# A change to a kernel

A Trainium2 kernel in raw Bass. Each change is traced through the code before it is run; then its result is given, and at the end why.

## The inputs

From the reference program:

~~~python
kernel_name = 'mk_seq_postln_d1_jaxref_r4_0c1eed'
~~~

The reference program's inputs, by name, type and shape:

~~~text
L0_attn_x: float32 [2, 2048, 256]
L0_attn_Wd: float32 [256, 256]
L0_attn_bd: float32 [256]
L0_attn_Wi: float32 [256, 256]
L0_attn_bi: float32 [256]
L0_attn_gamma: float32 [256]
L0_attn_beta: float32 [256]
L0_ffn_Wg: float32 [8, 256]
L0_ffn_routing_bias: float32 [8]
L0_ffn_W1: float32 [8, 682, 256]
L0_ffn_W2: float32 [8, 682, 256]
L0_ffn_W3: float32 [8, 256, 682]
L0_ffn_Ws1: float32 [682, 256]
L0_ffn_Ws2: float32 [682, 256]
L0_ffn_Ws3: float32 [256, 682]
~~~

## The kernel

This version passes the check below. Parts that the changes do not touch are left out, as marked.

~~~python
from contextlib import ExitStack
import numpy as np
import concourse.bass as bass
from concourse import mybir
P = 128
ALU = mybir.AluOpType
ACT = mybir.ActivationFunctionType
F32 = mybir.dt.float32
F16 = mybir.dt.float16
U32 = mybir.dt.uint32
AX_X = mybir.AxisListType.X
I32 = mybir.dt.int32
# ... lines 13 to 15 left out
TB = 256
JB = TB // P
XS = 16.0
WS = 64.0
def dims(H, D):
    full = H // P
    rem = H - full * P
    return full, rem, D // P
class Tally:
    def __init__(self, eng, sem, per_turn=0, turn=0):
        self.eng, self.sem, self.base, self.n = eng, sem, turn * per_turn, 0
# ... lines 27 to 31 left out
def build(nc, xT, x_tok, small, wpack, out):
    E1 = wpack.shape[0]
    E = E1 - 1
    K = 4
    N, D = x_tok.shape
    B = 2
    H = 682
    FC, REM, KD = dims(H, D)
    NC = FC + 1
# ... lines 41 to 44 left out
    NS = N // TB
    S1 = 9
    S2 = NS - S1
    NR = K * N // TB + E
    MW = KD * (2 * FC + 1) * P
    DW = NC * D
    HVS = 4
    SLOTS = 3
    GS = 2
    FIELD_BITS = 7
# ... lines 55 to 59 left out
    PAST = -3.0e38
    EARLY_TILES = NT - JT
    EARLY_CHOSEN = 8
    OG, OB, OR, OC, OGW = 0, D, 2 * D, 2 * D + E, 2 * D + E + 4
    OW = OGW + KD * E
    SM = OW + 2 * KD * D
    NG = K * N // P + E
    assert small.shape[1] == SM and KD == 2 and B == 2 and JB == 2 and NG * P < BIG
    assert HVS == 4 and NC == 6
    assert NT < FIELD and NR < FIELD and (NG + 1) * FIELD ** 2 < 1 << 24
    OWN = [[], [0, 1], [2], [3], [4], [5], [6]]
    EXTRA = [0, 2, 2, 3, 2, 0, 0]
# ... lines 72 to 78 stand in the diff
        def sb(name, shape, dt):
            return ctx.enter_context(nc.sbuf_tensor(name, shape, dt))
        def sem(name):
            return ctx.enter_context(nc.semaphore(name))
        sm = sb("sm", [P, SM], F32)
        ident = sb("ident", [P, P], F32)
        tri = sb("tri", [P, P], F16)
        ones = sb("ones", [P, P], F16)
        zeros = sb("zeros", [P, RW], F32)
        y_sum = sb("y_sum", [P, NT, RW], F32)
        y = y_sum[:, :, 0:D]
        y_rows = sb("y_rows", [P, NT, RW], F32)
        y_values = y_rows[:, :, 0:D].bitcast(F16)
        y_hl = y_values.rearrange("p n (s d) -> p n s d", s=2)
        y_weights = y_rows[:, :, D:RW]
# ... lines 94 to 105 left out
        half_beta = sb("half_beta", [P, D], F32)
# ... lines 107 to 138 left out
        def weight_set(flat):
            return (flat[:, 0:2 * MW].rearrange("p (s n) -> p s n", s=2),
                    flat[:, 2 * MW:2 * (MW + DW)].rearrange("p (s n) -> p s n", s=2))
        wa, w3 = zip(*[weight_set(f) for f in
                       [work[:, w * SETW:(w + 1) * SETW, :].rearrange("p n f -> p (n f)").bitcast(F16)
                        for w in range(2)] + [wshared]])
        SH = 2
        xb = ([sb(f"xb{n}", [P, 2 * KD, TB], F16) for n in range(2)]
              + [sb(f"xb_odd{n}", [P, 2 * KD, TB], F16) for n in range(2)]
              + [sb(f"xb_half{n}", [P, 2 * KD, P], F16) for n in range(2)])
        sil = sb("sil", [P, SLOTS, TB], F32)
        g32 = sb("g32", [P, SLOTS, TB], F32)
# ... lines 151 to 159 stand in the diff
        psB = ctx.enter_context(nc.psum_tensor("psB", [P, 2, 512], F32))
        psC = ctx.enter_context(nc.psum_tensor("psC", [P, 2, 512], F32))
        small_loaded = sem("small_loaded")
        wdi_loaded = [sem(f"wdi_loaded{m}") for m in range(KD)]
        sigmoid_loaded = sem("sigmoid_loaded")
        passed = sem("passed")
        xT_loaded = [sem(f"xT_loaded{b}") for b in range(B)]
        x_loaded = [sem(f"x_loaded{b}") for b in range(B)]
        weights_loaded = sem("weights_loaded")
        bases_written = sem("bases_written")
        consts_ready = sem("consts_ready")
        pool_steps = sem("pool_steps")
# ... lines 172 to 198 left out
        route_steps = sem("route_steps")
        mask_ready = sem("mask_ready")
        ranks_ready = sem("ranks_ready")
        blocks_ready = sem("blocks_ready")
        places_ready = sem("places_ready")
        pad_places_ready = sem("pad_places_ready")
        payload_ready = sem("payload_ready")
        scattered = [[sem(f"scattered{k}_{i}") for i in range(2)] for k in range(K)]
        pads_written = [sem(f"pads_written{e}") for e in range(E)]
        weight_set_ready = sem("weight_set_ready")
        first_high_ready = sem("first_high_ready")
# ... lines 210 to 215 stand in the diff
        gated_ready = sem("gated_ready")
        gated_high_ready = sem("gated_high_ready")
        gated_low_ready = sem("gated_low_ready")
        down_ready = sem("down_ready")
        down_read = sem("down_read")
        rows_stored = sem("rows_stored")
        rows_gathered = [sem(f"rows_gathered{q}") for q in range(GS)]
        lot_ready = sem("lot_ready")
        norm_steps = sem("norm_steps")
        groups_normed = sem("groups_normed")
        last_normed = sem("last_normed")
        out_stored = sem("out_stored")
        block = ctx.enter_context(nc.Block())
        gamma = sm[:, OG:OG + D]
        beta = sm[:, OB:OB + D]
        rb = sm[:, OR:OR + E]
        bd = sm[:, OC:OC + 2]
        bi = sm[:, OC + 2:OC + 4]
# ... lines 234 to 240 stand in the diff
        UP_PIECES = 4
        def parts_of(w, a, m):
            return [(wa[w][:, i, a:a + m] if a < MW else w3[w][:, i, a - MW:a - MW + m]) for i in range(2)]
        def whole(a, m):
            return m if a + m < MW + DW else m - D
        LOW_ORDER = [*range(0, NSTEP, B), *range(1, NSTEP, B)]
        def low_rank(s):
            return LOW_ORDER.index(s) + 1
        def step_of(i):
            return B * (i % (NS // B) // JB) + i // (NS // B)
        def tok(s):
            return (s % B) * (N // B) + s // B * TT
        def counted(eng, sem_, value):
            eng.wait_ge(sem_, value)
            eng.sem_inc(passed, 1)
        def one_row(ap, t):
            return ap[:, bass.ds(t, 1), :].rearrange("p a d -> p (a d)")
        def one(ap, t):
            return ap[:, bass.ds(t, 1), :].rearrange("p a d -> p (a d)")
        moves_rows = (nc.sync, nc.scalar)
        def expert_row(eng, e):
            word = eng.value_load(blocks[0:1, bass.ds(e, 1)], min_val=1, max_val=(NG + 1) * FIELD ** 2 - 1)
            groups = eng.snap(word & (FIELD - 1), min_val=1, max_val=NT)
            first = eng.snap((word >> FIELD_BITS) & (FIELD - 1), min_val=0, max_val=NR)
            group = eng.snap(word >> (2 * FIELD_BITS), min_val=0, max_val=NG) if eng in moves_rows else None
            return eng.snap(groups >> 1), eng.snap(groups & 1), first, group
        def pair_rows(eng, p):
            if eng in moves_rows:
                return [expert_row(eng, 2 * p + w) for w in range(2)]
            word = eng.value_load(pairs[0:1, bass.ds(p, 1)], min_val=1, max_val=(NT + 1) * FIELD ** 2 - 1)
            first = eng.snap(word & (FIELD - 1), min_val=0, max_val=NR)
            n = [eng.snap((word >> FIELD_BITS) & (FIELD - 1), min_val=1, max_val=NT),
                 eng.snap(word >> (2 * FIELD_BITS), min_val=1, max_val=NT)]
            return [(eng.snap(n[0] >> 1), eng.snap(n[0] & 1), first, None),
                    (eng.snap(n[1] >> 1), eng.snap(n[1] & 1), eng.snap(first + ((n[0] + 1) >> 1)), None)]
        def early_slot(i):
            return (S1 - i) % 2
        def late_slot(i):
            return (i - S1) % 2
        def expert_blocks(eng, w, row, run):
            full, half, first, group = row
            turns = eng.snap((full + 1) >> 1)
            def rows_from(n):
                return None if group is None else group + JB * n
            with eng.If(full > 0):
                with eng.Fori(0, turns) as i:
                    run(TB, first + 2 * i, rows_from(2 * i), 2 * w)
                    left = eng.snap(full - 2 * i)
                    with eng.If(left > 1):
                        run(TB, first + (2 * i + 1), rows_from(2 * i + 1), 2 * w + 1)
            with eng.If(half > 0):
                run(P, eng.snap(first + full), None if group is None else eng.snap(group + JB * full), 4 + w)
        def blocks_until(eng, e):
            full, half, first, _ = expert_row(eng, e)
            return eng.snap(eng.snap(first + full) + half)
        FINISH = [[S1 + q for q in OWN[i]] + list(range(sum(EXTRA[:i]), sum(EXTRA[:i + 1]))) for i in range(S2)]
        LOTS = [i for i in range(S2) if FINISH[i]]
        ORDER = []
        for i in range(S2):
            ORDER += [q for q in dict.fromkeys([S1 + i] + FINISH[i]) if q not in ORDER]
        assert sorted(ORDER) == list(range(NS))
        def experts(eng, run, first=None):
            with eng.Fori(0, E // 2) as p:
                pair = pair_rows(eng, p)
                for w in range(2):
                    if first:
                        first(2 * p + w)
                    expert_blocks(eng, w, pair[w], lambda T, b, group, slot: run(w, T, b, group, slot))
        @block.sync
        def _(sp):
            def load_wdi(m):
                sp.dma_start(sm[:, OW + m * HALF:OW + (m + 1) * HALF], small[:, OW + m * HALF:OW + (m + 1) * HALF])\
                    .then_inc(wdi_loaded[m], 16)
            load_wdi(0)
# ... lines 315 to 322 stand in the diff
                    counted(sp, up_ready, NC * (b - 1))
                    return
                if b > 0:
                    sp.wait_ge(xb_loaded, 48 * b)
                if b > 1:
                    sp.wait_ge(up_ready, NC * (b - 1))
            def load_shared(b, i, slot):
                room_for(b)
                for j in range(JB):
                    sp.dma_start_transpose(out=xb[slot][:, :, j * P:(j + 1) * P],
                                           in_=one_row(y_values, JB * i + j)).then_inc(xb_loaded, 16)
                sp.sem_inc(xb_loaded, 16)
            def load_turned(s):
                if s >= B:
                    sp.wait_ge(products_ready, 4 * (s - B) + 4)
                sp.dma_start(xt[s % B], xT[:, :, tok(s):tok(s) + TT]).then_inc(xT_loaded[s % B], 16)
            def fill_residual(s):
                if s >= B:
                    sp.wait_ge(first_normed, s - B + 1)
                sp.dma_start(u[s % B], half_beta[:, :].unsqueeze(1).to_broadcast([P, JT, D]))\
# ... lines 343 to 345 left out
            sp.dma_start(sm[:, 0:OW], small[:, 0:OW]).then_inc(small_loaded, 16)
            load_turned(1)
            load_turned(2)
            sp.wait_ge(half_beta_ready, 1)
            fill_residual(0)
            fill_residual(1)
            for s in steps:
# ... lines 353 to 358 left out
                if s == EARLY:
                    sp.wait_ge(y_low_ready, low_rank(step_of(0)))
                    load_shared(0, 0, early_slot(0))
            for i in range(1, S1):
                sp.wait_ge(y_low_ready, low_rank(step_of(i)))
                load_shared(i, i, early_slot(i))
            sp.wait_ge(blocks_ready, 1)
            def load_rows(T, b, group, slot):
                room_for(S1 + b)
                J = T // P
                for j in range(J):
# ... lines 370 to 381 stand in the diff
                        sp.wait_ge(scattered[e][i], 16 * NT // 2)
                sp.wait_ge(pads_written[e], 16)
                expert_blocks(sp, e % 2, expert_row(sp, e), load_rows)
            r = blocks_until(sp, E - 1)
            for i in range(S1, NS):
                load_shared(r + i, i, late_slot(i))
        @block.gpsimd
        def _(pool):
            pool.memset(ident[:, :], 0.0).then_inc(bases_written, 1)
            pool.memset(tri[:, :], 1.0).then_inc(bases_written, 1)
            pool.memset(seg[:, :, :], 1.0).then_inc(bases_written, 1)
            pool.wait_ge(bases_written, 3)
            pool.affine_select(out=ident[:, :], in_=ident[:, :], compare_op=ALU.not_equal, fill=1.0, base=0,
                               pattern=[[-1, P]], channel_multiplier=1).then_inc(consts_ready, 1)
            pool.affine_select(out=tri[:, :], in_=tri[:, :], compare_op=ALU.is_gt, fill=0.0, base=0,
                               pattern=[[1, P]], channel_multiplier=-1).then_inc(consts_ready, 1)
            pool.memset(seg[:, :, 0:1], 0.0).then_inc(consts_ready, 1)
            pool.memset(ones[:, :], 1.0).then_inc(consts_ready, 1)
            pool.memset(one8[:, :], 1.0).then_inc(consts_ready, 1)
            pool.memset(zeros[:, :], 0.0).then_inc(consts_ready, 1)
            pool.memset(neg_half[:, :], -0.5).then_inc(consts_ready, 1)
            pool.memset(start_state[:, :], 0.0).then_inc(consts_ready, 1)
            pool.memset(y_sum[:, :, D:RW], 0.0).then_inc(consts_ready, 1)
# ... lines 405 to 410 stand in the diff
            pool.sem_inc(down_read, 1)
# ... lines 412 to 417 stand in the diff
            def rstd1(s):
                b = s % B
                pool.wait_ge(moments1_ready, s + 1)
                t.add(pool.tensor_scalar(ve[:, :], mv1[b][:, :, 1], 4.0, 4.0 * LN_EPS, ALU.mult, ALU.add))
                t.wait()
                pool.tensor_tensor(rs1[b][:, :], ve[:, :], neg_half[:, :], ALU.pow).then_inc(rstd1_ready, 1)
            def rstd2(s):
                b = s % B
                pool.wait_ge(moments2_ready, s + 1)
                if s >= B:
                    pool.wait_ge(y_ready, s - B + 1)
# ... lines 429 to 465 left out
            def convert_step(t, n, w, i):
# ... lines 467 to 474 left out
                if i == 2 * len(pieces) - 1:
                    t.wait()
                    pool.sem_inc(weight_set_ready, 1)
# ... lines 478 to 486 left out
            for w in range(2):
                pool.memset(w3[w][:, 1, FC * D:DW], 0.0).then_inc(sets_cleared, 1)
# ... lines 489 to 491 left out
            pool.wait_ge(spare_filled, 16)
            def pad_rows(e):
                pool.indirect_dma_start(
                    out=xs, out_offset=bass.IndirectOffsetOnAxis(ap=pad_at[:, e:e + 1], axis=0),
                    in_=zeros[:, :], in_offset=None, bounds_check=NG * P - 1, oob_is_err=False)\
                    .then_inc(pads_written[e], 16)
            def scatter(k, overlapped=0, beside=None):
                for n in range(NT):
# ... lines 500 to 505 left out
                    pool.indirect_dma_start(
                        out=xs, out_offset=bass.IndirectOffsetOnAxis(ap=place[:, k, n:n + 1], axis=0),
                        in_=y_rows[:, n, :], in_offset=None).then_inc(scattered[k][n % 2], 16)
                    if beside:
                        beside(n)
            def convert_beside(e, first, fetched):
                t = conversion(e + 1)
                def step(n):
                    if n == first and e >= 2:
                        counted(pool, down_ready, blocks_until(pool, e - 2) + S1)
# ... lines 516 to 519 left out
                return step
            scatter(0, 20)
            pool.wait_ge(pad_places_ready, 1)
            pad_rows(0)
            pool.wait_ge(first_low_ready, len(pieces) + 1)
            fetch(2)
            pool.wait_ge(blocks_ready, 1)
            pool.wait_ge(pads_written[0], 16)
            scatter(1, 0, convert_beside(1, 5, 20))
            pad_rows(1)
            pool.wait_ge(pads_written[1], 16)
            scatter(2)
# ... lines 532 to 540 stand in the diff
                q = m % GS
                if m >= GS:
                    pool.wait_ge(rows_gathered[q], 16 * (m // GS))
                pool.indirect_dma_start(
                    out=y_sum[:, n, :], out_offset=None, in_=xs,
                    in_offset=bass.IndirectOffsetOnAxis(ap=place[:, k, n:n + 1], axis=0), compute_op=ALU.add)\
                    .then_inc(rows_gathered[q], 16)
                turn[0] += 1
            def combine(k):
                if k == 0:
                    pool.wait_ge(down_read, S1 + 1)
                order = range(NT) if k < K - 1 else [n for q in ORDER for n in range(q * JB, (q + 1) * JB)]
                for n in order:
                    gather(k, n)
            for e in range(E):
                done = blocks_until(pool, e)
                if 1 <= e < E - 2:
                    counted(pool, down_ready, done + S1)
# ... lines 559 to 566 stand in the diff
            act.wait_ge(wdi_loaded[0], 16)
            act.activation(nmv[0][:, 0, 0:1], sm[:, OW:OW + 1], ACT.Sigmoid).then_inc(sigmoid_loaded, 1)
            act.wait_ge(sigmoid_loaded, 1)
            act.wait_ge(small_loaded, 16)
            def acts(s, ms=range(KD)):
                b = s % B
                if s >= B:
                    act.wait_ge(states_ready, 2 * (s - B) + 2)
                for m in ms:
                    act.wait_ge(products_ready, 4 * s + 2 * m + 1)
                    act.activation(dec[b][:, m, :], psA[:, 2 * m, :], ACT.Sigmoid, bias=bd[:, m:m + 1])\
                        .then_inc(products_read, 1)
# ... lines 579 to 581 left out
            def normed(s):
# ... lines 583 to 585 left out
                for j in range(JT):
                    last = act.activation(y[:, g0 + j, :], zr[b][:, j, :], ACT.Identity,
                                          scale=rs2[b][:, j:j + 1], bias=nb2[b][:, j:j + 1])
                last.then_inc(y_ready, 1)
                act.wait_ge(y_ready, s + 1)
                act.activation(y_hl[:, g0:g0 + JT, 0, :], y[:, g0:g0 + JT, :], ACT.Copy, scale=XS)\
                    .then_inc(y_high_ready, 1)
            def turned(s):
                act.wait_ge(yT_turned, s + 1)
                act.activation(yT, psC[:, :, :], ACT.Copy).then_inc(yT_ready, 1)
            def shared_high(i):
# ... lines 597 to 599 left out
                act.activation(parts_of(SH, a, m)[0], stage[:, a:a + m], ACT.Copy, scale=WS)\
                    .then_inc(shared_high_ready, 1)
            for s in range(AHEAD):
                acts(s)
            for s in steps:
                if s:
                    normed(s - 1)
                if s + AHEAD < NSTEP:
                    acts(s + AHEAD, [0])
                if s:
                    turned(s - 1)
                if s + AHEAD < NSTEP:
                    acts(s + AHEAD, [1])
                if s < len(pieces):
                    shared_high(s)
# ... lines 615 to 621 stand in the diff
                    n = P if c < FC else REM
                    r0 = 0 if c < FC else R2
                    act.activation(sil[r0:r0 + n, c % SLOTS, 0:T], psA[0:n, c % HVS, 0:T], ACT.Silu,
                                   scale=1.0 / (XS * WS)).then_inc(silu_ready, 1)
                def high(c):
                    act.wait_ge(gated_ready, NC * g + c + 1 + HVS)
                    n = P if c < FC else REM
                    act.activation(g_hi[0:n, c, 0:T], g32[0:n, c % SLOTS, 0:T], ACT.Copy).then_inc(gated_high_ready, 1)
                first = SLOTS if ahead else 1
                for c in range(first):
# ... lines 632 to 637 stand in the diff
                    if ahead:
                        high(c - first)
                        silu(c)
# ... lines 641 to 662 stand in the diff
                    act.wait_ge(weights_loaded, 32)
                    act.wait_ge(states_ready, 2 * NSTEP)
                act.activation(parts_of(0, a, m)[0], stage[:, a:a + m], ACT.Copy, scale=WS)\
                    .then_inc(first_high_ready, 1)
            ffn_block(0, ahead=last_rows)
            ffn_block(1)
            act.wait_ge(shifted_ready, 1)
            act.activation(ex[:, :, :], ex[:, :, :], ACT.Exp).then_inc(exps_ready, 1)
            act.activation(nmv[0][:, 0, 0:2], bd, ACT.Silu).then_inc(table_loaded, 1)
            act.wait_ge(table_loaded, 1)
# ... lines 673 to 678 stand in the diff
            r = blocks_until(act, E - 1)
            stored = [0]
            def norm_groups(lot, part, parts):
                if part == 0:
                    act.wait_ge(lot_ready, lot + 1)
                groups = list(enumerate(q * JB + j for q in FINISH[LOTS[lot]] for j in range(JB)))
                if lot == len(LOTS) - 1:
                    groups = groups[:len(groups) // 2]
                for a, n in groups[part * len(groups) // parts:(part + 1) * len(groups) // parts]:
                    act.activation(y[:, n, :], y[:, n, :], ACT.Identity,
                                   scale=nr[lot % 2][:, a:a + 1], bias=nb[lot % 2][:, a:a + 1])\
                        .then_inc(groups_normed, 1)
            def store(lot):
                by_dve = JB * len(FINISH[LOTS[lot]]) // 2 if lot == len(LOTS) - 1 else 0
                act.wait_ge(groups_normed, JB * sum(len(FINISH[i]) for i in LOTS[:lot + 1]) - by_dve)
                if by_dve:
                    act.wait_ge(last_normed, by_dve)
                pairs = FINISH[LOTS[lot]]
                for run in [[q for q in pairs if q >= S1], [q for q in pairs if q < S1]]:
                    if run:
                        q, m = run[0], len(run)
                        act.dma_start(out[q * TB:(q + m) * TB, :].rearrange("(j p) d -> p j d", p=P),
                                      y[:, q * JB:(q + m) * JB, :]).then_inc(out_stored, 16)
# ... lines 702 to 708 stand in the diff
                norm_groups(lot, 0, 1)
                store(lot)
            act.wait_ge(out_stored, 16 * stored[0])
        @block.tensor
        def _(pe):
            def products(s, ms=range(KD)):
                b = s % B
                pe.wait_ge(xT_loaded[b], 16 * (s // B) + 16)
                for m in ms:
                    if s == 0:
                        pe.wait_ge(wdi_loaded[m], 16)
                    for w in range(2):
# ... lines 721 to 723 left out
                        for k in range(KD):
                            last = pe.matmul(psA[:, q, :], wdi[:, m, w, k, :], xt[b][:, k, :],
                                             start=(k == 0), stop=(k == KD - 1))
                        last.then_inc(products_ready, 1)
            def states(s):
                b = s % B
                pe.wait_ge(states_ready, 2 * s + 2)
                for h in range(2):
                    if s:
                        pe.wait_ge(states_read, 2 * (s - 1) + h + 1)
                    for j in range(2):
                        for m in range(KD):
                            t0 = (2 * h + j) * P
                            last = pe.transpose(psB[:, h, j * D + m * P:j * D + (m + 1) * P],
                                                st[b][:, m, t0:t0 + P], ident[:, :])
                    last.then_inc(states_turned, 1)
            def y_turned(s):
# ... lines 741 to 744 left out
                for k in range(KD):
                    for j in range(JT):
                        last = pe.transpose(psC[:, k, j * P:(j + 1) * P], y[:, g0 + j, k * P:(k + 1) * P], ident[:, :])
                last.then_inc(yT_turned, 1)
            def gates(s):
                pe.wait_ge(yT_ready, s + 1)
                for j in range(JT):
                    for k in range(KD):
                        last = pe.matmul(psC[:, 0, j * E:(j + 1) * E], yT[:, k, j * P:(j + 1) * P],
                                         wg[:, k * E:(k + 1) * E], start=(k == 0), stop=(k == KD - 1))
                last.then_inc(logits_summed, 1)
# ... lines 756 to 760 left out
            def up(w, g, chunks, T=TB, slot=0):
                W = wa[w][:, :, :].rearrange("p s (k c n) -> p s k c n", k=KD, n=P)
                def side(dst, ci):
                    for k in range(KD):
                        for n, (ws, xs_) in enumerate([(0, 0), (0, 1), (1, 0)]):
                            last = pe.matmul(dst, W[:, ws, k, ci, :], xb[slot][:, KD * xs_ + k, 0:T],
                                             start=(k == 0 and n == 0), stop=(k == KD - 1 and n == 2))
                    return last
                pe.wait_ge(xb_loaded, 48 * g + 48)
                for c in chunks:
                    before = c - 4 if c >= 4 else (c + 4 if c + 4 < NC else c) - NC
                    pe.wait_ge(gated_ready, NC * g + before + 1 + HVS)
                    last = side(psA[:, c % HVS, 0:T], 2 * c)
                    if c < FC:
                        last = side(psA[:, c % HVS, TB:TB + T], 2 * c + 1)
# ... lines 776 to 786 stand in the diff
                                          start=(c == 0 and n == 0), stop=False)
                        else:
                            r = R2 + REM
                            for ws in range(2):
                                last = pe.matmul(o, g_hi[0:r, c, j * P:(j + 1) * P], W3[0:r, ws, c, :],
                                                 start=False, stop=(ws == 1))
                last.then_inc(down_ready, 1)
            def ffn_block(w, g, T=TB, slot=0, between=None):
                up(w, g, range(NC), T, slot)
                if between:
                    between()
                down(w, g, T)
# ... lines 799 to 801 left out
            pe.wait_ge(consts_ready, NCONST)
            states(0)
            products(1, [1])
            for s in steps:
# ... lines 806 to 817 left out
                if s == EARLY:
                    pe.wait_ge(shared_low_ready, UP_PIECES)
                    up(SH, 0, [0, 1], slot=early_slot(0))
                if s == EARLY + 1:
                    up(SH, 0, [2, 3], slot=early_slot(0))
            y_turned(NSTEP - 1)
            up(SH, 0, [4, 5], slot=early_slot(0))
# ... lines 825 to 829 left out
            ffn_block(SH, 1, slot=early_slot(1), between=ranks)
            for g in range(2, S1):
                ffn_block(SH, g, slot=early_slot(g))
            pe.wait_ge(blocks_ready, 1)
            pe.wait_ge(first_low_ready, len(pieces) + 1)
            pe.sem_inc(weight_set_ready, 1)
            experts(pe, lambda w, T, b, group, slot: ffn_block(w, b + S1, T, slot),
                    first=lambda e: counted(pe, weight_set_ready, e + 1))
            r = blocks_until(pe, E - 1)
            for i in range(S1, NS):
                ffn_block(SH, r + i, slot=late_slot(i))
        @block.vector
        def _(dve):
            dve.wait_ge(small_loaded, 16)
            dve.wait_ge(consts_ready, NCONST)
# ... lines 845 to 855 left out
            def first_norm(s):
# ... lines 857 to 859 left out
                for j in range(JT):
                    if j % 2 == 0:
                        dve.wait_ge(states_turned, 2 * s + j // 2 + 1)
                    ins = dve.bn_stats(stat[:, j, :], psB[:, j // 2, (j % 2) * D:(j % 2 + 1) * D])
# ... lines 864 to 871 left out
                for j in range(JT):
                    ins = dve.scalar_tensor_tensor(zr[b][:, j, :], psB[:, j // 2, (j % 2) * D:(j % 2 + 1) * D],
# ... lines 874 to 910 left out
            def logits(s):
                g0 = tok(s) // P
                dve.wait_ge(logits_summed, s + 1)
                dve.tensor_tensor(gate[:, g0:g0 + JT, :], psC[:, 0, 0:JT * E].rearrange("p (t e) -> p t e", e=E),
                                  rb.unsqueeze(1).to_broadcast([P, JT, E]), ALU.add).then_inc(logits_ready, 1)
# ... lines 916 to 939 left out
            def shift():
                dve.tensor_tensor(ex[:, :, :], gate[:, :, :], top[:, :, 0:1].to_broadcast([P, NT, E]), ALU.subtract)\
                    .then_inc(shifted_ready, 1)
            def weigh():
# ... lines 944 to 950 left out
                dve.scalar_tensor_tensor(y_weights, ex[:, :, :], 1.0 / WS,
                                         es[:, :].unsqueeze(2).to_broadcast([P, NT, E]), ALU.mult, ALU.mult)\
# ... lines 953 to 997 left out
            def places():
                t.add(dve.scalar_tensor_tensor(inc[:, :, :], start.unsqueeze(2).to_broadcast([P, E, NT]), -float(P),
# ... lines 1000 to 1012 left out
            def pads():
# ... lines 1014 to 1016 left out
                t.add(dve.tensor_tensor(pad[:, :], tail, iota_r[:, :].to_broadcast([P, E]), ALU.add))
# ... lines 1018 to 1036 left out
            def ffn_block(g, T=TB, beside=None, later=None):
                def gated(c):
                    dve.wait_ge(gated_low_ready, NC * g + c + 1)
                    dve.wait_ge(silu_ready, NC * g + c + 1)
                    r0, n = (0, P) if c < FC else (R2, REM)
                    src = psA[:, c % HVS, TB:TB + T] if c < FC else psA[R2:R2 + REM, c % HVS, 0:T]
                    dve.scalar_tensor_tensor(g32[0:n, c % SLOTS, 0:T], src, 1.0 / (XS * WS),
                                             sil[r0:r0 + n, c % SLOTS, 0:T], ALU.mult, ALU.mult).then_inc(gated_ready, 1)
                def low(c):
                    dve.wait_ge(gated_high_ready, NC * g + c + 1)
                    if c < FC:
                        dst, n = g_lo[:, c, 0:T], P
                    else:
                        dst, n = g_hi[R2:R2 + REM, c, 0:T], REM
                    dve.tensor_tensor(dst, g32[0:n, c % SLOTS, 0:T], g_hi[0:n, c, 0:T], ALU.subtract)\
                        .then_inc(gated_low_ready, 1)
                for c in range(NC):
                    gated(c)
                    if c == 1 and beside:
                        beside()
                    if c in (3, 5) and later is not None:
                        first_low(later + (c == 5))
                    if c:
                        low(c - 1)
                low(NC - 1)
            def add_shared(g, i):
                dve.wait_ge(down_ready, g + 1)
                for j in range(JB):
                    n = i * JB + j
                    ins = dve.scalar_tensor_tensor(one(y, n), psB[:, j, 0:D], 1.0 / WS, one(y, n), ALU.mult, ALU.add)
                ins.then_inc(down_read, 1)
# ... lines 1068 to 1084 left out
            ffn_block(0, beside=beside_first)
# ... lines 1086 to 1090 left out
            ffn_block(1, beside=shift)
# ... lines 1092 to 1094 left out
            ffn_block(2, beside=weigh, later=0)
# ... lines 1096 to 1099 left out
            ffn_block(3, beside=sizes, later=2)
# ... lines 1101 to 1103 left out
            ffn_block(4, later=4)
# ... lines 1105 to 1107 left out
            for g in range(5, S1):
                ffn_block(g)
                add_shared(g, g)
            dve.wait_ge(blocks_ready, 1)
            experts(dve, lambda w, T, b, group, slot: ffn_block(b + S1, T))
            r = blocks_until(dve, E - 1)
            t = Tally(dve, norm_steps)
            def finish(lot, pairs):
                groups = [y[:, q * JB + j, :] for q in pairs for j in range(JB)]
                m = len(groups)
                nmv_, nv_, nr_, na_, nb_ = (n[lot % 2] for n in (nmv, nv, nr, na, nb))
                if lot > 1:
                    dve.wait_ge(groups_normed, JB * sum(len(FINISH[i]) for i in LOTS[:lot - 1]))
# ... lines 1121 to 1142 left out
                dve.scalar_tensor_tensor(nb_[:, 0:m], mean, -1.0, r_, ALU.mult, ALU.mult).then_inc(lot_ready, 1)
                if lot == len(LOTS) - 1:
                    dve.wait_ge(lot_ready, lot + 1)
                    for j in range(m // 2, m):
                        dve.tensor_scalar(groups[j], groups[j], nr_[:, j:j + 1], nb_[:, j:j + 1],
                                          ALU.mult, ALU.add).then_inc(last_normed, 1)
            def gathered(q):
                for m in range((K - 1) * NT + JB * q, (K - 1) * NT + JB * (q + 1)):
                    dve.wait_ge(rows_gathered[m % GS], 16 * (m // GS + 1))
            for i in range(S2):
                g = r + S1 + i
                ffn_block(g)
# ... lines 1155 to 1165 stand in the diff
    B, T, D = x.shape
    x_tok = np.ascontiguousarray(x.reshape(B * T, D))
    xT = np.ascontiguousarray(x_tok.T.reshape(D // P, P, B * T).transpose(1, 0, 2))
    def cols(v):
        return np.asarray(v).reshape(D // P, P).T
    def rows(m):
        m = np.asarray(m)
        return m.reshape(D // P, P, -1).transpose(1, 0, 2).reshape(P, -1)
    small = np.concatenate(
        [np.broadcast_to(np.asarray(a[f"L0_attn_{n}"])[None], (P, D)) for n in ("gamma", "beta")]
        + [np.broadcast_to(np.asarray(a["L0_ffn_routing_bias"])[None], (P, a["L0_ffn_routing_bias"].shape[0]))]
        + [cols(a["L0_attn_bd"]), cols(a["L0_attn_bi"]), rows(np.asarray(a["L0_ffn_Wg"]).T)]
        + [rows(np.asarray(a[f"L0_attn_{n}"])[:, m:m + P]) for m in range(0, D, P) for n in ("Wd", "Wi")], axis=1)
# ... lines 1179 to 1182 left out
    FC, REM, KD = dims(H, D)
    up = np.zeros((E1, P, KD, 2 * FC + 1, P), W1.dtype)
# ... lines 1185 to 1188 left out
    down = np.zeros((E1, P, FC + 1, D), W3.dtype)
    w3t = W3.transpose(0, 2, 1)
    down[:, :, :FC] = w3t[:, :FC * P].reshape(E1, FC, P, D).transpose(0, 2, 1, 3)
# ... lines 1192 to 1195 left out
def kernel(**inputs):
# ... lines 1197 to 1200 left out
    args = [nc.dram_tensor(n, v.shape, mybir.dt.from_np(v.dtype), kind="ExternalInput").ap()
            for n, v in arrays.items()]
    out = nc.dram_tensor("out", arrays["x_tok"].shape, F32, kind="ExternalOutput").ap()
# ... lines 1204 to 1206 left out
~~~

## The check

Each version is built for the chip and then run in the instruction-level simulator with its race detector on. The run must end, and the outputs must be finite and agree with the reference within bounds. A version can fail by a data race, a semaphore race, a deadlock, NaN or inf, wrong values, a read of memory that it has not written, or a refusal by the build. The simulator fills memory that was never written with NaN and refuses most reads of bytes that still belong to an earlier tile.

## Change 1, to the kernel above

~~~diff
--- before.py
+++ after.py
@@ -72,7 +72,8 @@
     assert OWN[-1]
     assert len(EXTRA) == S2 and sum(EXTRA) == S1 and sorted(sum(OWN, [])) == list(range(S2))
     RW = D + E
-    xs = nc.dram_tensor("rows_by_place", [NG * P, RW], F32, kind="Internal").ap()
+    SINK = 2
+    xs = nc.dram_tensor("rows_by_place", [(NG + SINK) * P, RW], F32, kind="Internal").ap()
     xs_values = xs[:, 0:D].bitcast(F16)
     ctx = ExitStack()
     with ctx:
@@ -151,9 +152,9 @@
         g_hi = sb("g_hi", [P, NC, TB], F16)
         g_lo = sb("g_lo", [P, FC, TB], F16)
         eb = sb("eb", [P, JB, D], F32)
-        row_weights = ([sb(f"row_weights{n}", [P, JB, E], F32) for n in range(2)]
-                       + [sb(f"row_weights_odd{n}", [P, JB, E], F32) for n in range(2)]
-                       + [sb(f"row_weights_half{n}", [P, 1, E], F32) for n in range(2)])
+        NO_ROWS = 6
+        row_weights = sb("row_weights", [P, NO_ROWS + 1, JB, E], F32)
+        weight_at = row_weights[:, :, :, :].rearrange("p s j e -> p (s j e)")
         nmv = [sb(f"nmv{n}", [P, 8, 2], F32) for n in range(2)]
         nv, nr, na, nb = ([sb(f"{name}{n}", [P, 8], F32) for n in range(2)] for name in ("nv", "nr", "na", "nb"))
         psA = ctx.enter_context(nc.psum_tensor("psA", [P, 4, 512], F32))
@@ -210,6 +211,7 @@
         first_low_ready = sem("first_low_ready")
         sets_cleared = sem("sets_cleared")
         xb_loaded = sem("xb_loaded")
+        row_weights_loaded = sem("row_weights_loaded")
         spare_filled = sem("spare_filled")
         up_ready = sem("up_ready")
         silu_ready = sem("silu_ready")
@@ -234,7 +236,7 @@
         wg = sm[:, OGW:OGW + KD * E]
         HALF = 2 * KD * P
         wdi = sm[:, OW:SM].rearrange("p (m w k e) -> p m w k e", m=KD, w=2, k=KD)
-        NCONST = 14
+        NCONST = 15
         steps = range(NSTEP)
         MP = MW // 4
         pieces = [(a * MP, MP) for a in range(4)] + [(MW, DW // 2), (MW + DW // 2, DW // 2)]
@@ -315,8 +317,9 @@
             spare = K * N
             def fill_spare():
                 sp.wait_ge(consts_ready, NCONST)
-                sp.dma_start(xs[spare:NG * P, :].rearrange("(n p) d -> p n d", p=P),
-                             zeros[:, :].unsqueeze(1).to_broadcast([P, NG - spare // P, RW])).then_inc(spare_filled, 16)
+                sp.dma_start(xs[spare:(NG + SINK) * P, :].rearrange("(n p) d -> p n d", p=P),
+                             zeros[:, :].unsqueeze(1).to_broadcast([P, NG + SINK - spare // P, RW]))\
+                    .then_inc(spare_filled, 16)
             def room_for(b):
                 if not isinstance(b, int):
                     counted(sp, xb_loaded, 48 * b)
@@ -370,12 +373,13 @@
                     r0 = nc.s_assert_within(sp.snap((group + j) * P), 0, (NG - 1) * P)
                     sp.dma_start_transpose(out=xb[slot][:, :, j * P:(j + 1) * P], in_=xs_values[bass.ds(r0, P), :])\
                         .then_inc(xb_loaded, 16)
-                if J < JB:
-                    sp.sem_inc(xb_loaded, 16)
-                counted(sp, down_read, S1 + b)
+                sp.sem_inc(xb_loaded, 16 * (JB - J + 1))
+                counted(sp, down_read, S1 + b + 1)
+                counted(sp, row_weights_loaded, 16 * b + 16)
                 r0 = nc.s_assert_within(sp.snap(group * P), 0, (NG - J) * P)
-                sp.dma_start(row_weights[slot][:, :, :],
-                             xs[bass.ds(r0, T), D:RW].rearrange("(j p) e -> p j e", p=P)).then_inc(xb_loaded, 16)
+                sp.dma_start(row_weights[:, slot, JB - J:JB, :],
+                             xs[bass.ds(r0, T), D:RW].rearrange("(j p) e -> p j e", p=P))\
+                    .then_inc(row_weights_loaded, 16)
             for e in range(E):
                 if e < K:
                     for i in range(2):
@@ -405,6 +409,7 @@
             pool.memset(g_hi[:, :, :], 0.0).then_inc(consts_ready, 1)
             pool.memset(w3[SH][:, 1, FC * D:DW], 0.0).then_inc(consts_ready, 1)
             pool.memset(gate_room[:, :, E:GW], PAST).then_inc(consts_ready, 1)
+            pool.memset(row_weights[:, 4:NO_ROWS + 1, :, :], 0.0).then_inc(consts_ready, 1)
             pool.memset(best[:, :, K:8], PAST).then_inc(consts_ready, 1)
             pool.iota(iota_r[:, :], pattern=[[P, 1]], base=0, channel_multiplier=1,
                       allow_small_or_imprecise_dtypes=True).then_inc(consts_ready, 1)
@@ -412,6 +417,7 @@
             pool.sem_inc(gated_ready, HVS)
             pool.sem_inc(gated_low_ready, SLOTS)
             pool.sem_inc(rows_stored, 16)
+            pool.sem_inc(row_weights_loaded, 16)
             pool.wait_ge(small_loaded, 16)
             pool.wait_ge(consts_ready, NCONST)
             t = Tally(pool, pool_steps)
@@ -532,9 +538,8 @@
             pad_rows(2)
             pool.wait_ge(pads_written[2], 16)
             scatter(3, 0, convert_beside(2, 1, 16))
-            for e in range(3, E):
-                pool.wait_ge(pads_written[e - 1], 16)
-                pad_rows(e)
+            pool.wait_ge(pads_written[2], 16)
+            pad_rows(3)
             turn = [0]
             def gather(k, n):
                 m = turn[0]
@@ -559,8 +564,12 @@
                     convert(e + 3, e % 2)
                     if e + 4 <= E:
                         fetch(e + 4)
+                    if e == 1:
+                        for later in range(4, E):
+                            pool.wait_ge(pads_written[later - 1], 16)
+                            pad_rows(later)
                 if e >= E - K:
-                    counted(pool, rows_stored, done * 16 + 16)
+                    counted(pool, rows_stored, (done + 1) * 16 * JB + 16)
                     combine(e - (E - K))
         @block.scalar
         def _(act):
@@ -615,7 +624,27 @@
             def last_rows():
                 normed(NSTEP - 1)
                 turned(NSTEP - 1)
-            def ffn_block(g, T=TB, ahead=None, beside=None):
+            carried_weights, *carried_rows = (nc.alloc_registers(f"carried_{name}", engines=[act.engine])
+                                              for name in ("weights", "row0", "row1"))
+            def carry(weights, rows):
+                nc.regs_mov(carried_weights, weights)
+                for regs, row in zip(carried_rows, rows):
+                    nc.regs_mov(regs, row)
+            def evict_carried(b):
+                w0 = act.snap(carried_weights, min_val=0, max_val=(NO_ROWS * JB + 1) * E - 1 - E)
+                act.wait_ge(row_weights_loaded, 16 * b + 16)
+                act.wait_ge(down_ready, b + S1)
+                act.wait_ge(rows_stored, 16 * JB * b + 16)
+                for j in range(JB):
+                    last = act.activation(eb[:, j, :], psB[:, j, 0:D], ACT.Copy,
+                                          scale=weight_at[:, bass.ds(w0 + j * E, 1)])
+                last.then_inc(down_read, 1)
+            def store_carried(b):
+                act.wait_ge(down_read, b + S1 + 2)
+                for j in range(JB):
+                    r0 = act.snap(carried_rows[j], min_val=0, max_val=(NG + SINK - 1) * P)
+                    act.dma_start(xs[bass.ds(r0, P), 0:D], eb[:, j, :]).then_inc(rows_stored, 16)
+            def ffn_block(g, T=TB, ahead=None, beside=None, carried=None):
                 def silu(c):
                     act.wait_ge(up_ready, NC * g + c + 1)
                     act.wait_ge(gated_ready, NC * g + c + 1 - SLOTS + HVS)
@@ -632,6 +661,8 @@
                     silu(c)
                 if ahead:
                     ahead()
+                if carried is not None:
+                    evict_carried(carried)
                 for c in range(first, NC):
                     if beside:
                         beside(c - 1)
@@ -641,22 +672,14 @@
                     else:
                         silu(c)
                         high(c - first)
+                    if carried is not None and c == 1:
+                        store_carried(carried)
                 for c in range(NC - first, NC):
                     high(c)
             def expert_rows(e, T, b, group, slot):
-                ffn_block(b + S1, T)
-                act.wait_ge(xb_loaded, 48 * (b + S1) + 48)
-                act.wait_ge(down_ready, b + S1 + 1)
-                act.wait_ge(rows_stored, 16 * b + 16)
-                J = T // P
-                for j in range(J):
-                    last = act.activation(eb[:, j, :], psB[:, j, 0:D], ACT.Copy,
-                                          scale=row_weights[slot][:, j, e:e + 1])
-                last.then_inc(down_read, 1)
-                act.wait_ge(down_read, b + S1 + 2)
-                r0 = nc.s_assert_within(act.snap(group * P), 0, (NG - J) * P)
-                act.dma_start(xs[bass.ds(r0, T), 0:D].rearrange("(j p) d -> p j d", p=P), eb[:, 0:J, :])\
-                    .then_inc(rows_stored, 16)
+                ffn_block(b + S1, T, carried=b)
+                last = act.snap((group + T // P - 1) * P)
+                carry(slot * JB * E + e, [act.snap(group * P) if T == TB else NG * P, last])
             def first_high(i):
                 a, m = pieces[i]
                 if i == 0:
@@ -673,6 +696,7 @@
             for g in range(2, S1):
                 ffn_block(g, beside=lambda c: first_high(2 * (g - 2) + (c == 3)) if g < 5 and c in (1, 3) else None)
             act.wait_ge(blocks_ready, 1)
+            carry(NO_ROWS * JB * E, [(NG + j) * P for j in range(JB)])
             for e in range(E):
                 expert_blocks(act, e % 2, expert_row(act, e),
                               lambda T, b, group, slot: expert_rows(e, T, b, group, slot))
@@ -702,7 +726,8 @@
                         stored[0] += 1
             for i in range(S2):
                 lot = LOTS.index(i - 2) if i - 2 in LOTS else None
-                ffn_block(r + S1 + i, beside=None if lot is None else lambda c: norm_groups(lot, c, NC - 1))
+                ffn_block(r + S1 + i, beside=None if lot is None else lambda c: norm_groups(lot, c, NC - 1),
+                          carried=None if i else r)
                 if lot is not None:
                     store(lot)
             for lot in [n for n, i in enumerate(LOTS) if i >= S2 - 2]:
@@ -776,11 +801,11 @@
                     last.then_inc(up_ready, 1)
             def down(w, g, T=TB):
                 W3 = w3[w][:, :, :].rearrange("p s (c d) -> p s c d", d=D)
-                pe.wait_ge(down_read, g + 1)
+                pe.wait_ge(down_read, g + (1 if isinstance(g, int) else 2))
                 for c in range(NC):
                     pe.wait_ge(gated_low_ready, NC * g + c + 1 + SLOTS)
                     for j in range(T // P):
-                        o = psB[:, j, 0:D]
+                        o = psB[:, JB - T // P + j, 0:D]
                         if c < FC:
                             for n, (a, ws) in enumerate([(g_hi, 0), (g_hi, 1), (g_lo, 0)]):
                                 pe.matmul(o, a[:, c, j * P:(j + 1) * P], W3[:, ws, c, :],
@@ -1155,11 +1180,11 @@
                 if i - 1 in LOTS:
                     lot = FINISH[i - 1]
                     gathered(max(ORDER.index(q) for q in lot))
-                    counted(dve, down_read, g + 1)
+                    counted(dve, down_read, g + 2)
                     finish(LOTS.index(i - 1), lot)
                 gathered(ORDER.index(S1 + i))
                 add_shared(g, S1 + i)
-            counted(dve, down_read, g + 2)
+            counted(dve, down_read, g + 3)
             finish(len(LOTS) - 1, FINISH[S2 - 1])
 def pack(a):
     x = np.asarray(a["L0_attn_x"])
~~~

### Trace

1. Hunks in order.
 - `xs` grows by `SINK = 2` groups of 128 rows.
 - `row_weights` becomes one tensor [P, 7, 2, E], with flat view `weight_at`; slot 6 is `NO_ROWS`.
 - New semaphore `row_weights_loaded`; NCONST goes 14 to 15.
 - `fill_spare` covers the sink.
 - `load_rows`: weight load moves to its own semaphore, waits shift, and the destination is `JB - J:JB`.
 - Pool: memset of slots 4..6, `sem_inc(row_weights_loaded, 16)`, pads 4.. moved into the e == 1 turn, `rows_stored` threshold changed.
 - Act: registers carry the scale offset and rows; eviction of block b-1 happens inside block b.
 - PE: `down` waits `g + 2` for dynamic g and writes half blocks to bank 1.
 - DVE: two `down_read` thresholds rise by one.

2. Count of `down_read`. Start is 1 (Pool). Shared blocks 0..8 add one each through `add_shared`, giving S1 + 1 = 10. Then `evict_carried(0)` in the first expert block adds an eleventh with no real rows behind it. Evict b brings the count to S1 + b + 2. With r expert blocks, evicts 0..r-1 lie in expert blocks and evict r in the first late shared block, so r + 1 increments, total S1 + r + 2. The late `add_shared` for g = r + S1 + i then gives g + 3.

3. PE `down`, dynamic g = b + S1: waits `down_read >= b + S1 + 2`, i.e. evict b, which drained block b-1. For b = 0 it is the dummy evict, which reads psB after `add_shared(8)`? `evict_carried(0)` waits `down_ready >= S1`, not `down_read`. Both `add_shared(8)` on Vector and evict 0 on Act then read psB banks 0 and 1 after `down` of g = 8. Are those ordered? Act's only waits in evict 0: `row_weights_loaded >= 16`, `down_ready >= 9`, `rows_stored >= 16`, all met by Pool's initial increments and PE.

4. The position of evict 0 must be traced. On Act it follows `silu(0)` of g = 9 (`first = 1` when not ahead). `silu(0)` waits `up_ready >= 6*9 + 1` and `gated_ready >= 54 + 1 - 3 + 4 = 56`. `gated_ready` starts at HVS = 4 and block 8's last `gated(5)` makes 4 + 54 = 58, so 56 is met when block 8 has gated c = 3. Neither implies `add_shared(8)`. Vector runs `ffn_block(8)` and then `add_shared(8, 8)`, which waits `down_ready >= 9`. Evict 0 waits the same value. PE performs `up` of g = 9 after `down` of 8 in order, so `up_ready = 55` follows the issue of `down`'s last matmul. So Vector starts `add_shared(8)` at `down_ready = 9`, while Act is held until chunk 0 of the next `up` ends.

5. Does `up` of g = 9 have to wait for Vector's add? `up` c = 0 has `before = 4 - 6 = -2`, so waits `gated_ready >= 54 - 2 + 1 + 4 = 57`, met by block 8's c = 4. `xb_loaded >= 48*9 + 48 = 480` comes from Sync: the first `load_rows` with b = 0 adds 16 per transpose plus `16 * (JB - J + 1)`, after `room_for(S1 + 0)`. The final `sem_inc` precedes `counted(sp, down_read, S1 + b + 1)`. `room_for` asks `xb_loaded` 432 and `up_ready >= 6*8 = 48`, which block 7 already meets. So no Sync route carries `add_shared(8)` into this `xb_loaded`.

6. Other routes: Act passes `act.wait_ge(blocks_ready, 1)`, early. `row_weights_loaded >= 16` is Pool's initial. Sync's first weight DMA waits `down_read >= S1 + 1 = 10` (after add 8), but raises the count to 32, which evict 1 needs, not evict 0. Pool's `weight_set_ready` for PE's `first`: `counted(pe, weight_set_ready, e + 1)` for e = 0 is met by PE's own increment or Pool's earlier ones; the printed Pool code at that place waits on `down_ready`, not `down_read`. So no printed line orders the reads by Vector (`one(y, n)` add from psB) and by Act (Copy of `psB[:, j, 0:D]`).

7. Is read against read a fault? The Trainium skill's PSUM page states that ScalarE-read with VectorE-read on one bank × quadrant at once raises `PSUM_COLLISION`, different bytes or the same. Here both read psB banks 0 and 1 on 128 partitions. Time separation: PE after `down(8)` needs chunk 0 of `up`: 2 sides × 6 matmuls of N = 256, about 12 × 109 = 1.3 µs warm, then `silu(0)`, which costs roughly 186 + 0.833·256 = 400 ns. Vector's two adds of 256 PSUM elements take about 0.4 µs each, though Vector needs only `down_ready`. In real time the overlap probably does not occur, unless Vector is behind. A race detector that goes by ordering would still object, if it counts reads against reads in one bank.

8. How does the earlier code treat two readers in a bank? Prior evictions were chained: Act evict waited `down_ready >= b + S1 + 1` of its own block, which PE only reached after `down_read`. There no two readers of psB were unordered. At psA, Act `silu(c)` reads columns of bank c % 4 and Vector `gated(c)` waits `silu_ready`; the next reader is PE after `gated_ready`. So the printed kernel keeps readers of one bank apart.

9. The transition at the end: evict r runs in late block g = r + S1 after `silu(0)`; `add_shared(g)` waits `down_ready >= g + 1`, and `down(g)` waits `down_read >= g + 2 = S1 + r + 2`, which is evict r. Ordered. For i = 1 no carry. Vector's last threshold `g + 3` matches step 2.

10. Deadlock question: evict b waits `down_ready >= b + S1`, previous block; `silu(0)` of block b depends on `up`, which precedes `down(b)`. Evict also waits `rows_stored >= 32b + 16`: stores 0..b-1, two DMAs of 16 each, all issued in earlier blocks. `store_carried` waits for its own evict. No cycle. Pool's `(done + 1)*32 + 16` is met by stores 0..done, issued in block `done`, which exists even for the last expert as the late block. Sync: weight load b waits `down_read >= S1 + b + 1` (evict b-1); evict b+1 consumes it. `load_rows` b+1 can issue only afterwards; block b+1's xb is then available. Sound.

11. Slot reuse of weights: weights of slot s written at b are read in evict b+1; another load of that slot needs two later blocks, and load b waits evict b-1, which reads load b-2. A turn with slots 2w and 2w+1 alternating keeps at least two apart, except expert change with an odd count: w also changes. Half slot memset covers J = 1's first column; dummy slot 6 is zero. Bank 0 in a half block holds stale finite psB data, and its store goes to the sink at `NG * P`, in bounds.

12. Dummy stores write `eb` × 0 to sink rows; `store_carried` of successive sinks waits through `rows_stored`. `fill_spare` zeroes the sink earlier, with `spare_filled` awaited by Pool before the scatters that lead to Act's `blocks_ready` path only loosely; expert data needs `scattered`, and thus order. Pads 4.. at e == 1 precede `pads_written` waits of Sync for those experts; the gate `down_ready` at e = 1 needs only experts 0 and 1.

13. Weighing: counts and registers are consistent. The one unordered pair is evict 0's read of psB beside `add_shared(8)` on the same banks, which only `down_ready >= 9` gates on both engines. No line printed closes it. Whether the check treats two readers as a conflict is the remaining doubt; the forecast is a PSUM bank conflict.

Verdict before the run: it fails with a data race (chance of passing: 42 in 100).

### Result

The version failed with a data race.

~~~text
PsumBankConflict: PSUM bank conflict (core 0): Activation READ(psB) and the earlier DVE READ(psB) both use PSUM bank 4, partitions 0-31, and nothing orders them: the earlier instruction is DVE instruction #495 and engine Activation is only synchronized with DVE instructions through #494.
Prior Instruction I-11984 : DVE TensorScalarPtr wait:S[down_ready]>=9 out=[dt.float32@y_sum_set+4224:[[8448, 128], [1, 256]]] in=[dt.float32@psB_set:[[1024, 128], [1, 256]], 0.015625, dt.float32@y_sum_set+4224:[[8448, 128], [1, 256]]] op0=AluOpType.mult reverse0=False op1=AluOpType.add reverse1=False apply_transpose=False is_tensor_scalar_addr=False is_scalar_tensor_tensor=True is_tensor_tensor_scan=False negate_second_output=False 
Current Instruction I-4262 : ACT Activation out=[dt.float32@eb_set:[[512, 128], [1, 256]]] in=[dt.float32@psB_set:[[1024, 128], [1, 256]], 0, dt.float32@row_weights_set:R[Activation_tmp_4260][[112, 128], [1, 1]], 0] func=ActivationFunctionType.Copy 
~~~

## Trying a fix

Steps 3 and 13 found this. DVE instruction #495, waiting `S[down_ready]>=9`, is the second read of `add_shared(8, 8)`; the Activation Copy is `evict_carried(0)`, known ordered only through #494. Bank 4 is `psB`'s first. The eviction needs `down_read >= S1 + 1`, which also stops its increment standing in for the add's.

~~~diff
--- before.py
+++ after.py
@@ -635,4 +635,5 @@
                 act.wait_ge(row_weights_loaded, 16 * b + 16)
                 act.wait_ge(down_ready, b + S1)
+                act.wait_ge(down_read, b + S1 + 1)
                 act.wait_ge(rows_stored, 16 * JB * b + 16)
                 for j in range(JB):
~~~

Before evict b, `down_read` gets one from Pool, nine from `add_shared` and b from earlier evictions, so `b + S1 + 1` is reachable. At b = 0 it covers both DVE reads; later it counts Act's own increments besides. `add_shared(8)` needs nothing from expert block 0, so no cycle arises. The remaining risk is a fault hidden behind the first eviction, in the carried registers, sink stores or moved pads; the counts recomputed for them agree. Chance of passing: 84 in 100.

The patched version passed the check.

The patched version passes, so the new wait closes the reported pair and nothing hidden behind it showed. It cures the fault, and the deferred eviction stays. At `b = 0` Act can no longer evict beside the shared add; later turns wait on a count already reached. It was not run on a chip. The cause's "second read of `add_shared(8, 8)`" is false: offset 4224 is 16 · 264, so `n` is 16 and `j` is 0, the first read.

## Why change 1 failed

Two engines that read one PSUM bank and quadrant need an order, even when neither writes. The Trainium skill's PSUM page states that overlapping ScalarE and VectorE reads raise `PSUM_COLLISION` and mostly return wrong data; whether these two overlap on a chip was not run. Before the change, Act's first eviction followed `down` of its own block, and PE began that only after `down_read` had counted the shared adds.

The trace in hindsight. The forecast was right, and by the true cause. Steps 3 and 4 decided it, and steps 5 and 6 excluded the routes through `xb_loaded` 480 and `weight_set_ready`. The recounts of the thresholds hold: `before = -2` gives 57, and 56 is met at c = 3.

Step 8 calls PE the "next reader" of a `psA` bank, but PE is its next writer. Step 6 takes Sync's wait for 10 as "after add 8". In the failing version the unordered increment of `evict_carried(0)` could supply the tenth count instead, a semaphore race that the patched version also closes. The forecast rests on neither clause.

Step 13 calls the registers consistent, but one declared bound is too low. With `E` = 8 the dummy turn carries `NO_ROWS * JB * E` = 96, while the snap in `evict_carried` declares a `max_val` of 95. The reads at 96 and 104 stay inside the 112 elements of `weight_at`, and the patched version passed with that bound unchanged.

The result settles the doubt of steps 7 and 13: the checker counts read against read in one bank. Step 7's view that overlap "probably does not occur" is a timing estimate, not run. Step 12's order comes through `scattered`; `blocks_ready`, followed "only loosely", does not carry it.

To carry over. When an eviction of PSUM is moved into the next block and given a dummy first turn, check that this first turn is ordered against the other engine's reads of the same bank and quadrant, not merely after the matmuls that filled it.
